# A change to a kernel

A Trainium2 kernel in raw Bass. Each change is traced through the code before it is run; then its result is given, and at the end why.

## The inputs

From the reference program:

~~~python
kernel_name = 'mk_adj_ffn_d1_adj_r2_e0c368'
~~~

The reference program's inputs, by name, type and shape:

~~~text
x: float32 [128, 64, 128]
adj: float32 [64, 64]
L0_gnn_W1: float32 [256, 128]
L0_gnn_b1: float32 [256]
L0_gnn_g1: float32 [256]
L0_gnn_be1: float32 [256]
L0_gnn_W2: float32 [128, 256]
L0_gnn_b2: float32 [128]
L0_gnn_g2: float32 [128]
L0_gnn_be2: float32 [128]
L0_ffn_router_w: float32 [8, 128]
L0_ffn_w1: float32 [8, 341, 128]
L0_ffn_w2: float32 [8, 128, 341]
L0_ffn_w3: float32 [8, 341, 128]
~~~

## The kernel

This version passes the check below. Parts that the changes do not touch are left out, as marked.

~~~python
import concourse.bass as bass
from concourse import mybir
from contextlib import ExitStack
P = 128
B, N, C = 128, 64, 128
TOK = B * N
T = TOK // P
GT = 4
GR = T // GT
GC = GT * P
QT = T // 4
HID = 256
HALVES = HID // P
E, TOPK, HF = 8, 2, 341
EPS = 1e-5
ACT_TILES = 2
CHUNKS = (20, 32, 12)
RING = 8
UNIT = 2
UNITS = RING // UNIT
SLOTS = tuple(-(-(TOPK * nt + E - 1) // RING) * RING for nt in CHUNKS)
NS = sum(SLOTS)
ROW = C + 1
HA = 342
HB = 2 * HF - HA
PAD = 512 - HA
KC = 114
KJ = (KC, KC, HF - 2 * KC)
def build(nc, x, adj, gw1, gw2, gvec, rw, w13, w2, out):
    f32, f32r, i32 = mybir.dt.float32, mybir.dt.float32r, mybir.dt.int32
    ACT, ALU, AX = mybir.ActivationFunctionType, mybir.AluOpType, mybir.AxisListType.X
    ds = bass.ds
    V, S = nc.vector, nc.scalar
    chunk0 = [sum(CHUNKS[:c]) for c in range(len(CHUNKS))]
    slot0 = [sum(SLOTS[:c]) for c in range(len(CHUNKS))]
    NTX, NSX = max(CHUNKS), max(SLOTS)
    G = [t // GT for t in chunk0] + [GR]
    MID = (G[1] + G[2]) // 2
    PARTS = ((0, G[1]), (G[1], MID), (MID, G[2]), (G[2], GR))
    sent = [nc.dram_tensor(f"sent{c}", [s * P, ROW], f32, kind="Internal").ap() for c, s in enumerate(SLOTS)]
    back = [nc.dram_tensor(f"back{c}", [s * P, C], f32, kind="Internal").ap() for c, s in enumerate(SLOTS)]
    with ExitStack() as ctx:
        def sb(name, shape, dt=f32):
            return ctx.enter_context(nc.sbuf_tensor(name, shape, dt))
        def sem(name):
            return ctx.enter_context(nc.semaphore(name))
        xs = sb("xs", [P, T, C])
        big = sb("big", [P, 2 * TOK + T])
        hid = [big[:, h * TOK:(h + 1) * TOK] for h in range(HALVES)]
        gout = hid[0]
        zrow = big[:, TOK:TOK + T * ROW].rearrange("p (t r) -> p t r", r=ROW)
        w13s = sb("w13s", [P, E * 2 * 2 * HF], f32r)
        w2s = sb("w2s", [KC, E * 3 * 2 * C], f32r)
        zTh, zTl = sb("zTh", [P, 2, P], f32r), sb("zTl", [P, 2, P], f32r)
# ... lines 55 to 57 left out
        def part(n):
            at[0] += n
            return arena[:, at[0] - n:at[0]]
# ... lines 61 to 65 left out
        zslot = part(RING * ROW).rearrange("p (s r) -> p s r", r=ROW)
# ... lines 67 to 69 left out
        ysl = part(RING * C).rearrange("p (s c) -> p s c", c=C)
        zTr = part(2 * GC).rearrange("p (b n) -> p b n", b=2)
        at[0] = lists_at
        tmp = [part(E * NTX) for _ in range(5)]
        pair = [part(TOPK * E * NTX), arena[:, lists_at:lists_at + TOPK * E * NTX]]
        so_e, slot_cmp = tmp[4][0:1, 0:NSX], arena[0:1, lists_at:lists_at + 4 * E * NTX]
        ran = part(E * NTX + 1)
        ident, ones = sb("ident", [P, P]), sb("ones", [P, P])
        blk, ahat = sb("blk", [P, P]), sb("ahat", [P, P])
        gw1s, gw2s = sb("gw1s", [P, HID]), sb("gw2s", [P, HALVES, C])
        vec, rws = sb("vec", [P, 9]), sb("rws", [P, E])
        b1, g1, be1 = vec[:, 0:2], vec[:, 2:4], vec[:, 4:6]
        b2, g2, be2 = vec[:, 6:7], vec[:, 7:8], vec[:, 8:9]
        zero = sb("zero", [P, ROW])
        st6 = sb("st6", [P, T, 6])
        hst = sb("hst", [P, HALVES, GR * 6])
        ost = sb("ost", [P, GR * 6])
        mean, rstd, nmr = sb("mean", [P, T]), sb("rstd", [P, T]), sb("nmr", [P, T])
        rv, rs, rt = sb("rv", [P, T]), sb("rs", [P, T]), sb("rt", [P, T])
        mv = sb("mv", [P, HALVES, 2])
# ... lines 90 to 94 left out
        idx = sb("idx", [P, TOPK, T], i32)
# ... lines 96 to 100 left out
        before = sb("before", [P, P])
        ps = ctx.enter_context(nc.psum_tensor("ps", [P, 8, 512], f32))
# ... lines 103 to 110 left out
        psz = ps[:, 4, 0:P]
        psh = ps[0:KC, 5, 0:3 * P]
        psy = [ps[:, b, 0:2 * C] for b in (6, 7)]
        x_in = [sem(f"x_in{q}") for q in range(4)]
        adj_in, par_in = sem("adj_in"), sem("par_in")
        stage13_in, stage2_in = sem("stage13_in"), sem("stage2_in")
        zeroed = sem("zeroed")
        consts, cleared = sem("consts"), sem("cleared")
        split = sem("split")
        stat_ok = sem("stat_ok")
        dseq = sem("dseq")
        root_in, root_out = sem("root_in"), sem("root_out")
        adj_col, adj_sc, adj_T, adj_ok = sem("adj_col"), sem("adj_sc"), sem("adj_T"), sem("adj_ok")
# ... lines 124 to 132 left out
        v2_ok, sel_ok, rank_mm = sem("v2_ok"), sem("sel_ok"), sem("rank_mm")
        routed, etab_ok = sem("routed"), sem("etab_ok")
        sent_k0, sent_k1 = [sem(f"sent_k0_{h}") for h in range(2)], sem("sent_k1")
        regate = sem("regate")
        slot_in = [sem(f"slot_in{u}") for u in range(UNITS)]
        slot_out = [sem(f"slot_out{u}") for u in range(UNITS)]
        zT_mm, zh_ok, zl_ok = sem("zT_mm"), sem("zh_ok"), sem("zl_ok")
        h13_mm, silu_ok, h_ok = sem("h13_mm"), sem("silu_ok"), sem("h_ok")
        hT_mm, hTh_ok, hTl_ok = sem("hT_mm"), sem("hTh_ok"), sem("hTl_ok")
        y_mm, y_lo, y_ev = sem("y_mm"), sem("y_lo"), sem("y_ev")
        got_k0, got_k1 = [sem(f"got_k0_{h}") for h in range(2)], sem("got_k1")
        stored = sem("stored")
        block = ctx.enter_context(nc.Block())
        @block.sync
        def _(sp):
            xv = x.rearrange("(t p) c -> p t c", p=P)
            def load_x(q):
                sp.dma_start(xs[:, q * QT:(q + 1) * QT, :], xv[:, q * QT:(q + 1) * QT, :]).then_inc(x_in[q], 16)
            sp.dma_start(blk[0:N, 0:N], adj).then_inc(adj_in, 16)
            sp.dma_start(blk[N:P, N:P], adj).then_inc(adj_in, 16)
            load_x(0)
            sp.dma_start(gw1s[:, :], gw1).then_inc(par_in, 16)
            sp.dma_start(vec[:, :], gvec).then_inc(par_in, 16)
            for q in range(1, 4):
                load_x(q)
            sp.dma_start(gw2s[:, :, :], gw2.rearrange("(h p) o -> p h o", p=P)).then_inc(par_in, 16)
            sp.dma_start(rws[:, :], rw).then_inc(par_in, 16)
            with sp.Fori(0, E) as e:
                sp.wait_ge(split, e * 4 + 1)
                sp.dma_start(st13, w13[:, ds(e * (2 * HF), 2 * HF)]).then_inc(stage13_in, 16)
                sp.dma_start(st2[0:KC, :].rearrange("p (j c) -> p j c", j=3)[:, 0:2, :],
                             w2[ds(e * HF, 2 * KC), :].rearrange("(j p) c -> p j c", p=KC)).then_inc(stage2_in, 16)
                sp.dma_start(st2[0:KJ[2], 2 * C:3 * C], w2[ds(e * HF + 2 * KC, KJ[2]), :]).then_inc(stage2_in, 16)
            def step(src, u, src_row, dst, dst_row, done):
                if done is not None:
                    sp.wait_ge(y_ev, done)
                if dst is not None:
                    sp.dma_start(dst[ds(dst_row, UNIT * P), :].rearrange("(s p) c -> p s c", p=P),
                                 ysl[:, UNIT * u:UNIT * u + UNIT, :]).then_inc(slot_out[u], 16)
                if src is not None:
                    sp.dma_start(zslot[:, UNIT * u:UNIT * u + UNIT, :],
                                 src[ds(src_row, UNIT * P), :].rearrange("(s p) c -> p s c", p=P)).then_inc(slot_in[u], 16)
            for c in range(len(CHUNKS)):
                sp.wait_ge(sent_k1, 16 * (chunk0[c] + CHUNKS[c]))
                for u in range(UNITS):
                    n = slot0[c] // UNIT + u
                    step(sent[c], u, u * UNIT * P,
                         back[c - 1] if c else None, (SLOTS[c - 1] - RING + u * UNIT) * P if c else None,
                         UNIT * (n - UNITS + 1) if c else None)
                with sp.Fori(1, SLOTS[c] // RING) as r:
                    for u in range(UNITS):
                        step(sent[c], u, r * (RING * P) + u * UNIT * P,
                             back[c], r * (RING * P) + (u * UNIT - RING) * P,
                             r * RING + (slot0[c] + u * UNIT - RING + UNIT))
            for u in range(UNITS):
                step(None, u, None, back[-1], (SLOTS[-1] - RING + u * UNIT) * P, NS - RING + (u + 1) * UNIT)
            ov = out.rearrange("(t p) c -> p t c", p=P)
            for c, nt in enumerate(CHUNKS):
                sp.wait_ge(got_k1, 16 * (chunk0[c] + nt))
                tiles = slice(chunk0[c], chunk0[c] + nt)
                sp.dma_start(ov[:, tiles, :], xs[:, tiles, :]).then_inc(stored, 16)
            sp.wait_ge(stored, 16 * len(CHUNKS))
        @block.gpsimd
        def _(gp):
            gp.memset(blk[0:N, N:P], 0.0).then_inc(cleared, 1)
            gp.memset(blk[N:P, 0:N], 0.0).then_inc(cleared, 1)
            gp.wait_ge(cleared, 2)
            gp.memset(st2, 0.0).then_inc(split, 1)
            gp.memset(zero[:, :], 0.0).then_inc(consts, 1)
            gp.memset(ident[:, :], 0.0).then_inc(consts, 1)
            gp.memset(ones[:, :], 1.0).then_inc(consts, 1)
            gp.iota(revi[:, :], [[-1, E]], base=E, channel_multiplier=0).then_inc(consts, 1)
            gp.iota(soi, [[1, NSX]], base=0, channel_multiplier=0).then_inc(consts, 1)
            gp.wait_ge(consts, 5)
            gp.affine_select(out=ident[:, :], in_=ident[:, :], compare_op=ALU.not_equal, fill=1.0,
                             base=0, pattern=[[-1, P]], channel_multiplier=1).then_inc(consts, 1)
            gp.affine_select(out=before[:, :], in_=zero[:, 0:P], compare_op=ALU.is_gt, fill=-1.0,
                             base=0, pattern=[[1, P]], channel_multiplier=-1).then_inc(consts, 1)
            gp.tensor_copy(rev[:, :], revi[:, :]).then_inc(consts, 1)
            gp.tensor_copy(so[:, :], soi).then_inc(consts, 1)
            with gp.Fori(0, E) as e:
                gp.wait_ge(stage13_in, e * 16 + 16)
                hi, lo = ds(e * (4 * HF), 2 * HF), ds(e * (4 * HF) + 2 * HF, 2 * HF)
# ... lines 216 to 219 left out
                parts = w2s[:, ds(e * (6 * C), 6 * C)].rearrange("p (j b c) -> p j b c", j=3, b=2)
                raw = st2[0:KC, :].rearrange("p (j c) -> p j c", j=3)
                gp.tensor_copy(parts[:, :, 0, :], raw).then_inc(split, 1)
                gp.wait_ge(split, e * 4 + 4)
                gp.tensor_tensor(parts[:, :, 1, :], raw, parts[:, :, 0, :].bitcast(f32), ALU.subtract).then_inc(split, 1)
            for c, s in enumerate(SLOTS):
                gp.dma_start(sent[c].rearrange("(p s) r -> p s r", p=P),
                             zero[:, :].unsqueeze(1).broadcast_to([P, s, ROW])).then_inc(zeroed, 16)
            gp.wait_ge(zeroed, 16 * len(CHUNKS))
            halves = [((t0, t0 + nt // 2), (t0 + nt // 2, t0 + nt)) for t0, nt in zip(chunk0, CHUNKS)]
            done0, got0 = [0, 0], [0, 0]
            for c, nt in enumerate(CHUNKS):
                gp.wait_ge(routed, c + 1)
                for k in range(TOPK):
                    for h, (a, b) in enumerate(halves[c]):
                        if k:
                            gp.wait_ge(sent_k0[h], 16 * done0[h])
                            gp.tensor_copy(zrow[:, a:b, C], gate2[:, a:b]).then_inc(regate, 1)
                            gp.wait_ge(regate, 2 * c + h + 1)
                        else:
                            done0[h] += b - a
                        for t in range(a, b):
                            gp.indirect_dma_start(sent[c], bass.IndirectOffsetOnAxis(idx[:, k, t:t + 1], 0),
                                                  zrow[:, t, :], None).then_inc(sent_k1 if k else sent_k0[h], 16)
            for c, nt in enumerate(CHUNKS):
                for u in range(UNITS):
                    gp.wait_ge(slot_out[u], 16 * ((slot0[c] + SLOTS[c]) // RING))
                for k in range(TOPK):
                    for h, (a, b) in enumerate(halves[c]):
                        if k:
                            gp.wait_ge(got_k0[h], 16 * got0[h])
                        else:
                            got0[h] += b - a
                        for t in range(a, b):
                            gp.indirect_dma_start(xs[:, t, :], None, back[c],
                                                  bass.IndirectOffsetOnAxis(idx[:, k, t:t + 1], 0),
                                                  compute_op=ALU.add).then_inc(got_k1 if k else got_k0[h], 16)
        @block.scalar
        def _(act):
            roots = [0]
            def root(cols):
                roots[0] += 1
                act.wait_ge(root_in, roots[0])
                S.activation(rs[:, cols], rv[:, cols], ACT.Sqrt).then_inc(root_out, 1)
            root(slice(0, 1))
            def ln_tile(g):
                if g >= 2 * QT // GT:
                    act.wait_ge(agg_mm, g - 2 * QT // GT + 1)
                for t in range((g + 1) * GT - ACT_TILES, (g + 1) * GT):
                    ins = S.activation(fring[:, t % (2 * QT), :], xs[:, t, :], ACT.Identity,
                                       bias=nmr[:, t:t + 1], scale=rstd[:, t:t + 1])
                ins.then_inc(f_act, 1)
            def agg_out(g, b, first=False):
                act.wait_ge(agg_mm, g + 1)
                if not first:
                    act.wait_ge(hid_mm, g * 2 - 2)
                S.activation(aggT[:, b, :], psA[b], ACT.Copy).then_inc(agg_ev, 1)
            def hid_out(g, b):
                for h in range(HALVES):
                    act.wait_ge(hid_mm, g * 2 + (h + 1))
                    S.activation(hid[h][:, ds(g * GC, GC)], psH[b][:, h, :], ACT.Identity,
                                 bias=b1[:, h:h + 1]).then_inc(hid_ev, 1)
            G1 = QT // GT
            root(slice(0, QT))
            act.wait_ge(nmr_ok, 1)
            for g in range(G1):
                ln_tile(g)
            act.wait_ge(par_in, 64)
            for g in range(GR):
                if g == G1 - 1:
                    root(slice(QT, T))
                    act.wait_ge(nmr_ok, 2)
                    ln_tile(g + 1)
                    ln_tile(g + 2)
# ... lines 294 to 300 left out
            root(slice(0, 2))
            act.wait_ge(bn1_ok, 1)
            with act.Fori(0, GR) as g:
                for h in range(HALVES):
                    S.activation(hid[h][:, ds(g * GC, GC)], hid[h][:, ds(g * GC, GC)], ACT.Relu,
                                 bias=bnsh[:, h:h + 1], scale=bnsc[:, h:h + 1]).then_inc(relu_ok, 1)
            root(slice(0, 1))
            act.wait_ge(bn2_ok, 1)
            def bn_apply(c):
                for g in range(chunk0[c] // GT, (chunk0[c] + CHUNKS[c]) // GT):
                    a = gout[:, g * GC:(g + 1) * GC]
                    S.activation(a, a, ACT.Identity, bias=bnsh[:, 2:3], scale=bnsc[:, 2:3]).then_inc(bnout, 1)
            def zr_out(g):
                act.wait_ge(zr_mm, g + 1)
                if g >= 2:
                    act.wait_ge(logit_mm, g - 1)
                S.activation(zTr[:, g % 2, :], psZ[g % 2], ACT.Copy).then_inc(zr_ev, 1)
            def scales(c):
                root(slice(chunk0[c], chunk0[c] + CHUNKS[c]))
            def exps(c):
                act.wait_ge(ex_in, c + 1)
                S.activation(tmp[1][:, 0:E * CHUNKS[c]], tmp[0][:, 0:E * CHUNKS[c]], ACT.Exp).then_inc(ex_out, 1)
                act.wait_ge(v2_ok, c + 1)
                S.activation(sm[:, 3, 0:CHUNKS[c]], sm[:, 2, 0:CHUNKS[c]], ACT.Exp).then_inc(ex_out, 1)
            def scales(p):
                root(slice(PARTS[p][0] * GT, PARTS[p][1] * GT))
            def pair_rows(p, exps_of=None):
                g0, g1 = PARTS[p]
                act.wait_ge(nmr_ok, 2 + p + 1)
                for g in range(g0, g1):
                    for t in range(g * GT, (g + 1) * GT - 1):
# ... lines 332 to 350 left out
            exps(2)
            def z_hi(g, i):
                act.wait_ge(zT_mm, g + 1)
                S.activation(zTh[:, i % 2, :], psz, ACT.Copy).then_inc(zh_ok, 1)
            def silu(g, i):
                act.wait_ge(h13_mm, g + 1)
                S.activation(sil[:, i % 2, :], ps13[i % 2][:, 0:HF], ACT.Silu).then_inc(silu_ok, 1)
            def hT_hi(g, i):
                act.wait_ge(hT_mm, g + 1)
                S.activation(hTh[:, i % 2, :], psh, ACT.Copy).then_inc(hTh_ok, 1)
            def y_low(g, i, used):
                act.wait_ge(y_mm, g + 1)
                if used is not None and i % UNIT == 0:
                    act.wait_ge(slot_out[i // UNIT], used)
                S.activation(ysl[:, i, :], psy[i % 2][:, C:2 * C], ACT.Copy, scale=zslot[:, i, C:ROW]).then_inc(y_lo, 1)
            z_hi(0, 0)
            for g in range(2 * RING):
                z_hi(g + 1, g + 1)
                silu(g, g)
                if g >= 1:
                    hT_hi(g - 1, g - 1)
                if g >= 2:
                    y_low(g - 2, (g - 2) % RING, 16 if g - 2 >= RING else None)
            with act.Fori(2, NS // RING - 1) as r:
                for i in range(RING):
                    g = r * RING + i
                    z_hi(g + 1, i + 1)
                    silu(g, i)
                    hT_hi(g - 1, i - 1)
                    y_low(g - 2, (i - 2) % RING, r * 16 if i >= 2 else r * 16 - 16)
            for i in range(RING + 2):
                g = NS - RING + i
                if i < RING - 1:
                    z_hi(g + 1, i + 1)
                if i < RING:
                    silu(g, i)
                if i < RING + 1:
                    hT_hi(g - 1, i - 1)
                y_low(g - 2, (i - 2) % RING, 16 * ((g - 2) // RING))
        @block.vector
        def _(dve):
            seq, roots, seen = [0], [0], [0]
            def link(ins):
                seq[0] += 1
                ins.then_inc(dseq, 1)
                dve.wait_ge(dseq, seq[0])
            def stats(groups):
                seen[0] += groups
                dve.wait_ge(stat_ok, seen[0])
            def rsqrt(dst, cols):
                roots[0] += 1
                a = rv[:, cols]
                dve.wait_ge(root_out, roots[0])
                link(V.reciprocal(dst, rs[:, cols]))
                link(V.tensor_tensor(rt[:, cols], dst, dst, ALU.mult))
                link(V.tensor_tensor(rt[:, cols], rt[:, cols], a, ALU.mult))
                link(V.tensor_scalar(rt[:, cols], rt[:, cols], -0.5, 1.5, ALU.mult, ALU.add))
                link(V.tensor_tensor(dst, dst, rt[:, cols], ALU.mult))
            dve.wait_ge(consts, 9)
            dve.wait_ge(cleared, 2)
            dve.wait_ge(adj_in, 32)
            link(V.tensor_tensor(blk[:, :], blk[:, :], ident[:, :], ALU.add))
            V.tensor_reduce(deg[:, 0:1], blk[:, :], AX, ALU.add).then_inc(adj_sc, 1)
            link(V.tensor_tensor(ahat[:, :], blk[:, :], ident[:, :], ALU.mult))
            link(V.tensor_reduce(deg[:, 1:2], ahat[:, :], AX, ALU.add))
            link(V.tensor_tensor(deg[:, 2:3], deg[:, 0:1], deg[:, 1:2], ALU.subtract))
            dve.wait_ge(adj_col, 1)
            V.tensor_tensor(rv[:, 0:1], psA[0][:, 0:1], deg[:, 2:3], ALU.add).then_inc(root_in, 1)
            rsqrt(deg[:, 3:4], slice(0, 1))
            V.tensor_scalar(blk[:, :], blk[:, :], deg[:, 3:4], None, ALU.mult).then_inc(adj_sc, 1)
            dve.wait_ge(adj_T, 1)
            V.tensor_scalar(ahat[:, :], psA[1][:, 0:P], deg[:, 3:4], None, ALU.mult).then_inc(adj_ok, 1)
            def ln_stats(t0, n):
                cols = slice(t0, t0 + n)
                s = st6[:, cols, :]
                link(V.tensor_tensor(rs[:, cols], s[:, :, 1], s[:, :, 4], ALU.subtract))
                link(V.tensor_tensor(rt[:, cols], rs[:, cols], rs[:, cols], ALU.mult))
                link(V.tensor_tensor(mean[:, cols], s[:, :, 1], s[:, :, 4], ALU.add))
                link(V.tensor_scalar(mean[:, cols], mean[:, cols], 0.5, None, ALU.mult))
                link(V.tensor_tensor(rv[:, cols], s[:, :, 2], s[:, :, 5], ALU.add))
                link(V.tensor_scalar(rv[:, cols], rv[:, cols], 1.0 / C, EPS, ALU.mult, ALU.add))
                V.scalar_tensor_tensor(rv[:, cols], rt[:, cols], 0.25, rv[:, cols], ALU.mult, ALU.add).then_inc(root_in, 1)
            def ln_scales(t0, n):
                cols = slice(t0, t0 + n)
                ln_stats(t0, n)
                rsqrt(rstd[:, cols], cols)
                V.scalar_tensor_tensor(nmr[:, cols], mean[:, cols], -1.0, rstd[:, cols], ALU.mult, ALU.mult).then_inc(nmr_ok, 1)
            def x_stats(q):
                dve.wait_ge(x_in[q], 16)
                for t in range(q * QT, (q + 1) * QT):
                    ins = V.bn_stats(st6[:, t, :], xs[:, t, :])
                ins.then_inc(stat_ok, 1)
            def ln_group(g):
                if g >= 2 * QT // GT:
                    dve.wait_ge(agg_mm, g - 2 * QT // GT + 1)
                for t in range(g * GT, (g + 1) * GT - ACT_TILES):
                    ins = V.tensor_scalar(fring[:, t % (2 * QT), :], xs[:, t, :],
                                          mean[:, t:t + 1], rstd[:, t:t + 1], ALU.subtract, ALU.mult)
                ins.then_inc(f_ready, 1)
            def hid_stats(g):
                for h in range(HALVES):
                    dve.wait_ge(hid_ev, g * 2 + h + 1)
                    ins = V.bn_stats(hst[:, h, g * 6:(g + 1) * 6], hid[h][:, g * GC:(g + 1) * GC])
                ins.then_inc(stat_ok, 1)
# ... lines 455 to 469 left out
            def bn_finish(n, gamma, beta, at, done):
                V.tensor_scalar(rv[:, 0:n], mv[:, 0:n, 1], EPS, None, ALU.add).then_inc(root_in, 1)
                rsqrt(rstd[:, 0:n], slice(0, n))
                link(V.tensor_tensor(bnsc[:, at:at + n], rstd[:, 0:n], gamma, ALU.mult))
                link(V.tensor_tensor(rt[:, 0:n], mv[:, 0:n, 0], bnsc[:, at:at + n], ALU.mult))
                V.tensor_tensor(bnsh[:, at:at + n], beta, rt[:, 0:n], ALU.subtract).then_inc(done, 1)
# ... lines 476 to 478 left out
            def gout_out(g, b):
                dve.wait_ge(out_mm, g + 1)
                a = gout[:, ds(g * GC, GC)]
                V.tensor_scalar(a, psA[b], b2, None, ALU.add).then_inc(out_ev, 1)
                dve.wait_ge(out_ev, g + 1)
                V.bn_stats(ost[:, ds(g * 6, 6)], a).then_inc(stat_ok, 1)
# ... lines 485 to 490 left out
            def residuals(p):
                g0, g1 = PARTS[p]
                for g in range(g0, g1):
                    dve.wait_ge(outT_mm, g + 1)
                    a = xs[:, g * GT:(g + 1) * GT, :].rearrange("p t c -> p (t c)")
                    V.tensor_tensor(a, psT[g % 3], a, ALU.add).then_inc(x2_ok, 1)
                    if g > g0:
                        row_stats(g - 1)
                row_stats(g1 - 1).then_inc(stat_ok, 1)
                stats(1)
            def row_stats(g):
                dve.wait_ge(x2_ok, g + 1)
                for t in range(g * GT, (g + 1) * GT):
                    ins = V.bn_stats(st6[:, t, :], xs[:, t, :])
                return ins
            def route(c):
# ... lines 507 to 519 left out
                V.tensor_tensor(et(d), lg.rearrange("p t e -> p e t"), over_e(mx), ALU.subtract).then_inc(ex_in, 1)
                dve.wait_ge(ex_in, c + 1)
                link(V.scalar_tensor_tensor(et(key), et(d), 0.0, over_t(rev[:, :]), ALU.is_equal, ALU.mult))
                link(V.tensor_reduce(k1, te(key), AX, ALU.max))
                link(V.tensor_tensor(et(m1), over_t(rev[:, :]), over_e(k1), ALU.is_equal))
                link(V.scalar_tensor_tensor(pf, m1, -1e30, d, ALU.mult, ALU.add))
                V.tensor_reduce(v2, te(pf), AX, ALU.max).then_inc(v2_ok, 1)
                dve.wait_ge(v2_ok, c + 1)
                link(V.tensor_tensor(et(key), et(pf), over_e(v2), ALU.is_equal))
                link(V.tensor_tensor(et(key), et(key), over_t(rev[:, :]), ALU.mult))
                link(V.tensor_reduce(k1, te(key), AX, ALU.max))
                link(V.tensor_tensor(et(m2), over_t(rev[:, :]), over_e(k1), ALU.is_equal))
                V.tensor_tensor(both, m1, m2, ALU.add).then_inc(sel_ok, 1)
                dve.wait_ge(ex_out, 2 * c + 2)
                link(V.tensor_reduce(s, te(ex), AX, ALU.add))
                link(V.scalar_tensor_tensor(den, s, 1e-9, e2, ALU.mult, ALU.add))
# ... lines 536 to 541 left out
                starts = ran[:, 0:n].rearrange("p (e t) -> p e t", t=nt)[:, :, 0]
                dve.wait_ge(rank_mm, c + 1)
                link(V.tensor_tensor_scan(ran[:, 1:n + 1], ones[:, 0:1].broadcast_to([P, n]), tot, 0.0, ALU.mult, ALU.add))
                link(V.tensor_tensor(cn, ends, starts, ALU.subtract))
# ... lines 546 to 552 left out
                with nc.allow_low_precision(reason="places are whole numbers below 2**24"):
# ... lines 554 to 556 left out
                    V.tensor_reduce(idx[:, :, t0:t0 + nt], places.rearrange("p k (e t) -> p k t e", t=nt),
                                    AX, ALU.add).then_inc(routed, 1)
                dve.wait_ge(routed, c + 1)
                cmp = slot_cmp[:, 0:E * ns].rearrange("p (s e) -> p s e", e=E)
                link(V.tensor_tensor(cmp, so[0:1, 0:ns].unsqueeze(2).broadcast_to([1, ns, E]),
                                     cum[0:1, :].unsqueeze(1).broadcast_to([1, ns, E]), ALU.is_ge))
                link(V.tensor_reduce(so_e[:, 0:ns], cmp, AX, ALU.add))
                V.tensor_scalar(etab[0:1, slot0[c]:slot0[c] + ns], so_e[:, 0:ns], float(E - 1), None, ALU.min).then_inc(etab_ok, 1)
            link(V.memset(ran[:, 0:1], 0.0))
            def pair_rows(p):
                g0, g1 = PARTS[p]
                residuals(p)
                ln_scales(g0 * GT, (g1 - g0) * GT)
                for t in range(g0 * GT + GT - 1, g1 * GT, GT):
                    V.tensor_scalar(zrow[:, t, 0:C], xs[:, t, :], mean[:, t:t + 1], rstd[:, t:t + 1],
                                    ALU.subtract, ALU.mult).then_inc(z_dve, 1)
# ... lines 573 to 578 left out
            route(2)
            dve.wait_ge(etab_ok, len(CHUNKS))
            link(V.memset(hsl[:, :, HF:3 * KC], 0.0))
            def z_lo(g, i):
                dve.wait_ge(zh_ok, g + 1)
                V.tensor_tensor(zTl[:, i % 2, :], psz, zTh[:, i % 2, :].bitcast(f32), ALU.subtract).then_inc(zl_ok, 1)
            def gated(g, i):
                dve.wait_ge(silu_ok, g + 1)
                V.tensor_tensor(hsl[:, i % 2, 0:HF], ps13[i % 2][:, HF:2 * HF], sil[:, i % 2, :], ALU.mult).then_inc(h_ok, 1)
            def hT_lo(g, i):
                dve.wait_ge(hTh_ok, g + 1)
                V.tensor_tensor(hTl[:, i % 2, :], psh, hTh[:, i % 2, :].bitcast(f32), ALU.subtract).then_inc(hTl_ok, 1)
            def y_out(g, i):
                dve.wait_ge(y_lo, g + 1)
                V.scalar_tensor_tensor(ysl[:, i, :], psy[i % 2][:, 0:C], zslot[:, i, C:ROW], ysl[:, i, :],
                                       ALU.mult, ALU.add).then_inc(y_ev, 1)
            z_lo(0, 0)
            for g in range(RING):
                z_lo(g + 1, g + 1)
                gated(g, g)
                if g >= 1:
# ... lines 600 to 612 left out
                    z_lo(g + 1, i + 1)
                if i < RING:
                    gated(g, i)
                if i < RING + 1:
                    hT_lo(g - 1, i - 1)
                y_out(g - 2, (i - 2) % RING)
        @block.tensor
        def _(pe):
            mm = nc.tensor.matmul
            dve_sc = [0]
            pe.wait_ge(adj_sc, 1)
            mm(psA[0][:, 0:1], blk[:, :], ones[:, 0:1], start=True, stop=True).then_inc(adj_col, 1)
            pe.wait_ge(adj_sc, 2)
            nc.tensor.transpose(psA[1][:, 0:P], blk[:, :], ident[:, :]).then_inc(adj_T, 1)
            pe.wait_ge(adj_ok, 1)
            pe.wait_ge(par_in, 64)
            def agg(g, b, ring, first=False):
                pe.wait_ge(f_ready, g + 1)
                pe.wait_ge(f_act, g + 1)
                if not first:
                    pe.wait_ge(agg_ev, g - 1)
                for u in range(GT):
                    ins = mm(psA[b][:, u * P:(u + 1) * P], fring[:, ring + u, :], ahat[:, :], start=True, stop=True)
                ins.then_inc(agg_mm, 1)
            def hidden(g, b, first=False):
                pe.wait_ge(agg_ev, g + 1)
                if not first:
                    pe.wait_ge(hid_ev, g * 2 - 2)
                for h in range(HALVES):
                    mm(psH[b][:, h, :], gw1s[:, h * P:(h + 1) * P], aggT[:, b, :], start=True, stop=True).then_inc(hid_mm, 1)
            agg(0, 0, 0, True)
            for g in range(GR):
# ... lines 645 to 647 left out
            def graph_out(g, b):
                pe.wait_ge(out_ev, g - 1)
                for h in range(HALVES):
                    pe.wait_ge(relu_ok, g * 2 + (h + 1))
                    ins = mm(psA[b], gw2s[:, h, :], hid[h][:, ds(g * GC, GC)], start=(h == 0), stop=(h == HALVES - 1))
                ins.then_inc(out_mm, 1)
# ... lines 654 to 658 left out
            with pe.Fori(1, GR // 2) as j:
                graph_out(j * 2, 0)
                graph_out(j * 2 + 1, 1)
            def back_to_rows(*groups):
                for g in range(*groups):
                    pe.wait_ge(bnout, g + 1)
                    if g >= 3:
                        pe.wait_ge(x2_ok, g - 2)
                    for u in range(GT):
                        ins = nc.tensor.transpose(psT[g % 3][:, u * P:(u + 1) * P],
                                                  gout[:, g * GC + u * P:g * GC + (u + 1) * P], ident[:, :])
                    ins.then_inc(outT_mm, 1)
            def z_cols(g, b, first=False):
                pe.wait_ge(z_ok, g + 1)
                pe.wait_ge(z_dve, g + 1)
                if not first:
                    pe.wait_ge(zr_ev, g - 1)
                for u in range(GT):
                    ins = nc.tensor.transpose(psZ[b][:, u * P:(u + 1) * P], zrow[:, g * GT + u, 0:C], ident[:, :])
                ins.then_inc(zr_mm, 1)
            def logits(g, b, c):
                pe.wait_ge(zr_ev, g + 1)
                for u in range(GT):
                    ins = mm(psL[c % 2][:, ds((g * GT + (u - chunk0[c])) * E, E)], zTr[:, b, u * P:(u + 1) * P],
                             rws[:, :], start=True, stop=True)
                ins.then_inc(logit_mm, 1)
            def ranks(c):
                n = E * CHUNKS[c]
                pe.wait_ge(sel_ok, c + 1)
                if c:
                    pe.wait_ge(routed, c)
                mm(psR[:, 0:n], before[:, :], tmp[3][:, 0:n], start=True, stop=True)
                mm(psR[:, n:2 * n], ones[:, :], tmp[3][:, 0:n], start=True, stop=True).then_inc(rank_mm, 1)
            def columns(p, c, rows=None, ranks_of=None):
                g0, g1 = PARTS[p]
# ... lines 694 to 714 left out
            def zT(g, i, turn, first=False):
                if not first:
                    pe.wait_ge(zl_ok, g)
                if i % UNIT == 0:
                    pe.wait_ge(slot_in[i // UNIT], turn)
                nc.tensor.transpose(psz, zslot[:, i, 0:C], ident[:, :]).then_inc(zT_mm, 1)
            def w13_at(e, part, c0, n):
                return w13s[:, ds(e * (4 * HF) + (part * 2 * HF + c0), n)]
            def w2_at(e, j, k):
                return w2s[0:k, ds(e * (6 * C) + j * 2 * C, 2 * C)]
            def h13(g, i, e):
                b = i % 2
                cols = ((ps13[b][:, 0:HA], 0, HA), (ps13[b][:, HA:2 * HF], HA, HB))
                for z, part, st, sp_ in ((zTh, 0, True, False), (zTh, 1, False, False), (zTl, 0, False, True)):
                    for o, c0, n in cols:
                        ins = mm(o, z[:, b, :], w13_at(e, part, c0, n), start=st, stop=sp_)
                ins.then_inc(h13_mm, 1)
            def hT(g, i, first=False):
                pe.wait_ge(h_ok, g + 1)
                if not first:
                    pe.wait_ge(hTl_ok, g)
                for j in range(3):
                    ins = nc.tensor.transpose(psh[:, j * P:(j + 1) * P], hsl[:, i % 2, j * KC:(j + 1) * KC], ident[:, :])
                ins.then_inc(hT_mm, 1)
            def y(g, i, e, first=False):
                if not first:
                    pe.wait_ge(y_ev, g - 1)
                for j, k in enumerate(KJ):
                    for h in (hTh, hTl):
                        ins = mm(psy[i % 2], h[0:k, i % 2, j * P:(j + 1) * P], w2_at(e, j, k),
                                 start=(j == 0 and h is hTh), stop=(j == 2 and h is hTl))
                ins.then_inc(y_mm, 1)
            def experts(g, n):
                return nc.values_load_multi_w_load_instructions(
                    etab[0:1, ds(g, n)], engines=(mybir.EngineType.PE,), min_val=0, max_val=E - 1,
                    skip_runtime_bounds_check_because="the table is clamped to E - 1 and counts from 0")[1]
            def addresses(e, e2):
                if e is not None:
                    for part in range(2):
                        for c0, n in ((0, HA), (HA, HB)):
                            pe.lower_ap(w13_at(e, part, c0, n))
                if e2 is not None:
                    for j, k in enumerate(KJ):
                        pe.lower_ap(w2_at(e2, j, k))
# ... lines 759 to 768 left out
            HR = RING // 2
# ... lines 770 to 800 left out
def kernel(x, adj, L0_gnn_W1, L0_gnn_b1, L0_gnn_g1, L0_gnn_be1, L0_gnn_W2, L0_gnn_b2, L0_gnn_g2, L0_gnn_be2,
# ... lines 802 to 822 left out
    args = [nc.dram_tensor(k, v.shape, mybir.dt.from_np(v.dtype), kind="ExternalInput").ap() for k, v in arrays.items()]
    out = nc.dram_tensor("out_rows", (TOK, C), mybir.dt.float32, kind="ExternalOutput").ap()
# ... lines 825 to 828 left out
~~~

## The check

Each version is built for the chip and then run in the instruction-level simulator with its race detector on. The run must end, and the outputs must be finite and agree with the reference within bounds. A version can fail by a data race, a semaphore race, a deadlock, NaN or inf, wrong values, a read of memory that it has not written, or a refusal by the build. The simulator fills memory that was never written with NaN and refuses most reads of bytes that still belong to an earlier tile.

## Change 1, to the kernel above

~~~diff
--- before.py
+++ after.py
@@ -20,7 +20,7 @@
 UNITS = RING // UNIT
 SLOTS = tuple(-(-(TOPK * nt + E - 1) // RING) * RING for nt in CHUNKS)
 NS = sum(SLOTS)
-ROW = C + 1
+ROW = C + 2
 HA = 342
 HB = 2 * HF - HA
 PAD = 512 - HA
@@ -38,14 +38,16 @@
     MID = (G[1] + G[2]) // 2
     PARTS = ((0, G[1]), (G[1], MID), (MID, G[2]), (G[2], GR))
     sent = [nc.dram_tensor(f"sent{c}", [s * P, ROW], f32, kind="Internal").ap() for c, s in enumerate(SLOTS)]
-    back = [nc.dram_tensor(f"back{c}", [s * P, C], f32, kind="Internal").ap() for c, s in enumerate(SLOTS)]
+    back = nc.dram_tensor("back", [SLOTS[0] * P, C], f32, kind="Internal").ap()
+    home = [None] + [nc.dram_tensor(f"home{c}", [(TOPK * CHUNKS[c] + 1) * P, C], f32, kind="Internal").ap()
+                     for c in range(1, len(CHUNKS))]
     with ExitStack() as ctx:
         def sb(name, shape, dt=f32):
             return ctx.enter_context(nc.sbuf_tensor(name, shape, dt))
         def sem(name):
             return ctx.enter_context(nc.semaphore(name))
         xs = sb("xs", [P, T, C])
-        big = sb("big", [P, 2 * TOK + T])
+        big = sb("big", [P, 2 * TOK + 2 * T])
         hid = [big[:, h * TOK:(h + 1) * TOK] for h in range(HALVES)]
         gout = hid[0]
         zrow = big[:, TOK:TOK + T * ROW].rearrange("p (t r) -> p t r", r=ROW)
@@ -74,13 +76,16 @@
         pair = [part(TOPK * E * NTX), arena[:, lists_at:lists_at + TOPK * E * NTX]]
         so_e, slot_cmp = tmp[4][0:1, 0:NSX], arena[0:1, lists_at:lists_at + 4 * E * NTX]
         ran = part(E * NTX + 1)
+        def home_of(g):
+            return big[:, (g - G[1]) * GT * TOPK * C:(g - G[1] + 1) * GT * TOPK * C].rearrange(
+                "p (t k c) -> p t k c", k=TOPK, c=C)
         ident, ones = sb("ident", [P, P]), sb("ones", [P, P])
         blk, ahat = sb("blk", [P, P]), sb("ahat", [P, P])
         gw1s, gw2s = sb("gw1s", [P, HID]), sb("gw2s", [P, HALVES, C])
         vec, rws = sb("vec", [P, 9]), sb("rws", [P, E])
         b1, g1, be1 = vec[:, 0:2], vec[:, 2:4], vec[:, 4:6]
         b2, g2, be2 = vec[:, 6:7], vec[:, 7:8], vec[:, 8:9]
-        zero = sb("zero", [P, ROW])
+        blank = sb("blank", [P, ROW])
         st6 = sb("st6", [P, T, 6])
         hst = sb("hst", [P, HALVES, GR * 6])
         ost = sb("ost", [P, GR * 6])
@@ -114,7 +119,7 @@
         x_in = [sem(f"x_in{q}") for q in range(4)]
         adj_in, par_in = sem("adj_in"), sem("par_in")
         stage13_in, stage2_in = sem("stage13_in"), sem("stage2_in")
-        zeroed = sem("zeroed")
+        zeroed, blanked = sem("zeroed"), sem("blanked")
         consts, cleared = sem("consts"), sem("cleared")
         split = sem("split")
         stat_ok = sem("stat_ok")
@@ -136,11 +141,14 @@
         regate = sem("regate")
         slot_in = [sem(f"slot_in{u}") for u in range(UNITS)]
         slot_out = [sem(f"slot_out{u}") for u in range(UNITS)]
+        slot_home = [sem(f"slot_home{u}") for u in range(UNITS)]
         zT_mm, zh_ok, zl_ok = sem("zT_mm"), sem("zh_ok"), sem("zl_ok")
         h13_mm, silu_ok, h_ok = sem("h13_mm"), sem("silu_ok"), sem("h_ok")
         hT_mm, hTh_ok, hTl_ok = sem("hT_mm"), sem("hTh_ok"), sem("hTl_ok")
         y_mm, y_lo, y_ev = sem("y_mm"), sem("y_lo"), sem("y_ev")
         got_k0, got_k1 = [sem(f"got_k0_{h}") for h in range(2)], sem("got_k1")
+        dest_ok, summed, added = sem("dest_ok"), sem("summed"), sem("added")
+        home_in = {g: sem(f"home_in{g}") for g in range(G[1], GR)}
         stored = sem("stored")
         block = ctx.enter_context(nc.Block())
         @block.sync
@@ -163,42 +171,65 @@
                 sp.dma_start(st2[0:KC, :].rearrange("p (j c) -> p j c", j=3)[:, 0:2, :],
                              w2[ds(e * HF, 2 * KC), :].rearrange("(j p) c -> p j c", p=KC)).then_inc(stage2_in, 16)
                 sp.dma_start(st2[0:KJ[2], 2 * C:3 * C], w2[ds(e * HF + 2 * KC, KJ[2]), :]).then_inc(stage2_in, 16)
-            def step(src, u, src_row, dst, dst_row, done):
-                if done is not None:
-                    sp.wait_ge(y_ev, done)
-                if dst is not None:
-                    sp.dma_start(dst[ds(dst_row, UNIT * P), :].rearrange("(s p) c -> p s c", p=P),
-                                 ysl[:, UNIT * u:UNIT * u + UNIT, :]).then_inc(slot_out[u], 16)
-                if src is not None:
-                    sp.dma_start(zslot[:, UNIT * u:UNIT * u + UNIT, :],
-                                 src[ds(src_row, UNIT * P), :].rearrange("(s p) c -> p s c", p=P)).then_inc(slot_in[u], 16)
-            for c in range(len(CHUNKS)):
+            def load(c, u, row):
+                sp.dma_start(zslot[:, UNIT * u:UNIT * u + UNIT, :],
+                             sent[c][ds(row, UNIT * P), :].rearrange("(s p) r -> p s r", p=P)).then_inc(slot_in[u], 16)
+            def store_back(u, row, done):
+                sp.wait_ge(y_ev, done)
+                sp.dma_start(back[ds(row, UNIT * P), :].rearrange("(s p) c -> p s c", p=P),
+                             ysl[:, UNIT * u:UNIT * u + UNIT, :]).then_inc(slot_out[u], 16)
+            def rows_sent(c):
                 sp.wait_ge(sent_k1, 16 * (chunk0[c] + CHUNKS[c]))
+            RP = RING * P
+            rows_sent(0)
+            for u in range(UNITS):
+                load(0, u, u * UNIT * P)
+            with sp.Fori(1, SLOTS[0] // RING) as r:
                 for u in range(UNITS):
-                    n = slot0[c] // UNIT + u
-                    step(sent[c], u, u * UNIT * P,
-                         back[c - 1] if c else None, (SLOTS[c - 1] - RING + u * UNIT) * P if c else None,
-                         UNIT * (n - UNITS + 1) if c else None)
-                with sp.Fori(1, SLOTS[c] // RING) as r:
-                    for u in range(UNITS):
-                        step(sent[c], u, r * (RING * P) + u * UNIT * P,
-                             back[c], r * (RING * P) + (u * UNIT - RING) * P,
-                             r * RING + (slot0[c] + u * UNIT - RING + UNIT))
+                    store_back(u, r * RP + (u * UNIT - RING) * P, r * RING + (u * UNIT + UNIT - RING))
+                    load(0, u, r * RP + u * UNIT * P)
+            rows_sent(1)
             for u in range(UNITS):
-                step(None, u, None, back[-1], (SLOTS[-1] - RING + u * UNIT) * P, NS - RING + (u + 1) * UNIT)
+                store_back(u, (SLOTS[0] - RING + u * UNIT) * P, SLOTS[0] - RING + u * UNIT + UNIT)
+                load(1, u, u * UNIT * P)
+            with sp.Fori(1, SLOTS[1] // RING) as r:
+                for u in range(UNITS):
+                    sp.wait_ge(slot_home[u], r * 32)
+                    load(1, u, r * RP + u * UNIT * P)
+            rows_sent(2)
             ov = out.rearrange("(t p) c -> p t c", p=P)
-            for c, nt in enumerate(CHUNKS):
-                sp.wait_ge(got_k1, 16 * (chunk0[c] + nt))
-                tiles = slice(chunk0[c], chunk0[c] + nt)
-                sp.dma_start(ov[:, tiles, :], xs[:, tiles, :]).then_inc(stored, 16)
-            sp.wait_ge(stored, 16 * len(CHUNKS))
+            def store(g, groups=1):
+                sp.dma_start(ov[:, g * GT:(g + groups) * GT, :], xs[:, g * GT:(g + groups) * GT, :]).then_inc(stored, 16)
+            def load_home(g, c):
+                rows = home[c][(g - G[c]) * GT * TOPK * P:(g + 1 - G[c]) * GT * TOPK * P, :]
+                sp.dma_start(home_of(g), rows.rearrange("(t p k) c -> p t k c", p=P, k=TOPK)).then_inc(home_in[g], 16)
+            for r in range(SLOTS[2] // RING):
+                for u in range(UNITS):
+                    sp.wait_ge(slot_home[u], 32 * (SLOTS[1] // RING + r))
+                    load(2, u, r * RP + u * UNIT * P)
+                    n = r * UNITS + u - UNITS
+                    if 0 <= n < G[2] - G[1]:
+                        load_home(G[1] + n, 1)
+            sp.wait_ge(got_k1, 16 * CHUNKS[0])
+            store(0, G[1])
+            for g in range(G[1], G[2]):
+                sp.wait_ge(added, g - G[1] + 1)
+                store(g)
+            for u in range(UNITS):
+                sp.wait_ge(slot_home[u], 32 * ((NS - SLOTS[0]) // RING))
+            for g in range(G[2], GR):
+                load_home(g, 2)
+            for g in range(G[2], GR):
+                sp.wait_ge(added, g - G[1] + 1)
+                store(g)
+            sp.wait_ge(stored, 16 * (1 + GR - G[1]))
         @block.gpsimd
         def _(gp):
             gp.memset(blk[0:N, N:P], 0.0).then_inc(cleared, 1)
             gp.memset(blk[N:P, 0:N], 0.0).then_inc(cleared, 1)
             gp.wait_ge(cleared, 2)
             gp.memset(st2, 0.0).then_inc(split, 1)
-            gp.memset(zero[:, :], 0.0).then_inc(consts, 1)
+            gp.memset(blank[:, :], 0.0).then_inc(consts, 1)
             gp.memset(ident[:, :], 0.0).then_inc(consts, 1)
             gp.memset(ones[:, :], 1.0).then_inc(consts, 1)
             gp.iota(revi[:, :], [[-1, E]], base=E, channel_multiplier=0).then_inc(consts, 1)
@@ -206,7 +237,7 @@
             gp.wait_ge(consts, 5)
             gp.affine_select(out=ident[:, :], in_=ident[:, :], compare_op=ALU.not_equal, fill=1.0,
                              base=0, pattern=[[-1, P]], channel_multiplier=1).then_inc(consts, 1)
-            gp.affine_select(out=before[:, :], in_=zero[:, 0:P], compare_op=ALU.is_gt, fill=-1.0,
+            gp.affine_select(out=before[:, :], in_=blank[:, 0:P], compare_op=ALU.is_gt, fill=-1.0,
                              base=0, pattern=[[1, P]], channel_multiplier=-1).then_inc(consts, 1)
             gp.tensor_copy(rev[:, :], revi[:, :]).then_inc(consts, 1)
             gp.tensor_copy(so[:, :], soi).then_inc(consts, 1)
@@ -223,8 +254,12 @@
                 gp.wait_ge(split, e * 4 + 4)
                 gp.tensor_tensor(parts[:, :, 1, :], raw, parts[:, :, 0, :].bitcast(f32), ALU.subtract).then_inc(split, 1)
             for c, s in enumerate(SLOTS):
-                gp.dma_start(sent[c].rearrange("(p s) r -> p s r", p=P),
-                             zero[:, :].unsqueeze(1).broadcast_to([P, s, ROW])).then_inc(zeroed, 16)
+                gp.wait_ge(zeroed, 16 * c)
+                gp.iota(blank[:, C + 1:ROW].bitcast(i32), [[0, 1]], base=TOPK * CHUNKS[c] * P,
+                        channel_multiplier=1).then_inc(blanked, 1)
+                gp.wait_ge(blanked, c + 1)
+                gp.dma_start(sent[c].rearrange("(s p) r -> p s r", p=P),
+                             blank[:, :].unsqueeze(1).broadcast_to([P, s, ROW])).then_inc(zeroed, 16)
             gp.wait_ge(zeroed, 16 * len(CHUNKS))
             halves = [((t0, t0 + nt // 2), (t0 + nt // 2, t0 + nt)) for t0, nt in zip(chunk0, CHUNKS)]
             done0, got0 = [0, 0], [0, 0]
@@ -235,25 +270,45 @@
                         if k:
                             gp.wait_ge(sent_k0[h], 16 * done0[h])
                             gp.tensor_copy(zrow[:, a:b, C], gate2[:, a:b]).then_inc(regate, 1)
-                            gp.wait_ge(regate, 2 * c + h + 1)
                         else:
                             done0[h] += b - a
+                        gp.iota(zrow[:, a:b, C + 1].bitcast(i32), [[TOPK * P, b - a]],
+                                base=(a - chunk0[c]) * TOPK * P + k, channel_multiplier=TOPK).then_inc(dest_ok, 1)
+                        if k:
+                            gp.wait_ge(regate, 2 * c + h + 1)
+                        gp.wait_ge(dest_ok, 4 * c + 2 * k + h + 1)
                         for t in range(a, b):
                             gp.indirect_dma_start(sent[c], bass.IndirectOffsetOnAxis(idx[:, k, t:t + 1], 0),
                                                   zrow[:, t, :], None).then_inc(sent_k1 if k else sent_k0[h], 16)
-            for c, nt in enumerate(CHUNKS):
-                for u in range(UNITS):
-                    gp.wait_ge(slot_out[u], 16 * ((slot0[c] + SLOTS[c]) // RING))
-                for k in range(TOPK):
-                    for h, (a, b) in enumerate(halves[c]):
-                        if k:
-                            gp.wait_ge(got_k0[h], 16 * got0[h])
-                        else:
-                            got0[h] += b - a
-                        for t in range(a, b):
-                            gp.indirect_dma_start(xs[:, t, :], None, back[c],
-                                                  bass.IndirectOffsetOnAxis(idx[:, k, t:t + 1], 0),
-                                                  compute_op=ALU.add).then_inc(got_k1 if k else got_k0[h], 16)
+            gathers = [(k, h, t) for k in range(TOPK) for h, (a, b) in enumerate(halves[0]) for t in range(a, b)]
+            def scatter(i, c, y_count):
+                gp.wait_ge(y_ev, y_count)
+                gp.indirect_dma_start(home[c], bass.IndirectOffsetOnAxis(zslot[:, i, C + 1:ROW].bitcast(i32), 0),
+                                      ysl[:, i, :], None, bounds_check=TOPK * CHUNKS[c] * P - 1,
+                                      oob_is_err=False).then_inc(slot_home[i // UNIT], 16)
+            for n in range(SLOTS[1]):
+                if n == RING:
+                    for u in range(UNITS):
+                        gp.wait_ge(slot_out[u], 16 * (SLOTS[0] // RING))
+                scatter(n % RING, 1, slot0[1] + n + 1)
+                if RING <= n < RING + len(gathers):
+                    k, h, t = gathers[n - RING]
+                    if k and t == halves[0][h][0]:
+                        gp.wait_ge(got_k0[h], 16 * (halves[0][h][1] - halves[0][h][0]))
+                    gp.indirect_dma_start(xs[:, t, :], None, back, bass.IndirectOffsetOnAxis(idx[:, k, t:t + 1], 0),
+                                          compute_op=ALU.add).then_inc(got_k1 if k else got_k0[h], 16)
+            for n in range(SLOTS[2]):
+                scatter(n % RING, 2, slot0[2] + n + 1)
+                if n >= RING and n - RING < 2 * (G[2] - G[1]):
+                    g, step = G[1] + (n - RING) // 2, (n - RING) % 2
+                    y = home_of(g)
+                    if step == 0:
+                        gp.wait_ge(home_in[g], 16)
+                        gp.tensor_tensor(y[:, :, 0, :], y[:, :, 0, :], y[:, :, 1, :], ALU.add).then_inc(summed, 1)
+                    else:
+                        gp.wait_ge(summed, g - G[1] + 1)
+                        a = xs[:, g * GT:(g + 1) * GT, :]
+                        gp.tensor_tensor(a, a, y[:, :, 0, :], ALU.add).then_inc(added, 1)
         @block.scalar
         def _(act):
             roots = [0]
@@ -358,26 +413,33 @@
             def hT_hi(g, i):
                 act.wait_ge(hT_mm, g + 1)
                 S.activation(hTh[:, i % 2, :], psh, ACT.Copy).then_inc(hTh_ok, 1)
-            def y_low(g, i, used):
+            R0 = SLOTS[0] // RING
+            def y_low(g, i, turn, by_pool=False):
                 act.wait_ge(y_mm, g + 1)
-                if used is not None and i % UNIT == 0:
-                    act.wait_ge(slot_out[i // UNIT], used)
-                S.activation(ysl[:, i, :], psy[i % 2][:, C:2 * C], ACT.Copy, scale=zslot[:, i, C:ROW]).then_inc(y_lo, 1)
-            z_hi(0, 0)
-            for g in range(2 * RING):
-                z_hi(g + 1, g + 1)
-                silu(g, g)
-                if g >= 1:
-                    hT_hi(g - 1, g - 1)
-                if g >= 2:
-                    y_low(g - 2, (g - 2) % RING, 16 if g - 2 >= RING else None)
-            with act.Fori(2, NS // RING - 1) as r:
+                if i % UNIT == 0 and by_pool:
+                    act.wait_ge(slot_home[i // UNIT], turn * 32 - R0 * 32)
+                elif i % UNIT == 0 and not (isinstance(turn, int) and turn == 0):
+                    act.wait_ge(slot_out[i // UNIT], turn * 16)
+                S.activation(ysl[:, i, :], psy[i % 2][:, C:2 * C], ACT.Copy, scale=zslot[:, i, C:C + 1]).then_inc(y_lo, 1)
+            def turn(r, old=False, new=False):
                 for i in range(RING):
                     g = r * RING + i
                     z_hi(g + 1, i + 1)
                     silu(g, i)
-                    hT_hi(g - 1, i - 1)
-                    y_low(g - 2, (i - 2) % RING, r * 16 if i >= 2 else r * 16 - 16)
+                    if i or not (isinstance(r, int) and r == 0):
+                        hT_hi(g - 1, i - 1)
+                    if i >= 2:
+                        y_low(g - 2, i - 2, r, new)
+                    elif not (isinstance(r, int) and r == 0):
+                        y_low(g - 2, i + RING - 2, r - 1, old)
+            z_hi(0, 0)
+            turn(0)
+            turn(1)
+            with act.Fori(2, R0 + 1) as r:
+                turn(r)
+            turn(R0 + 1, old=False, new=True)
+            with act.Fori(R0 + 2, NS // RING - 1) as r:
+                turn(r, old=True, new=True)
             for i in range(RING + 2):
                 g = NS - RING + i
                 if i < RING - 1:
@@ -386,7 +448,7 @@
                     silu(g, i)
                 if i < RING + 1:
                     hT_hi(g - 1, i - 1)
-                y_low(g - 2, (i - 2) % RING, 16 * ((g - 2) // RING))
+                y_low(g - 2, (i - 2) % RING, (g - 2) // RING, True)
         @block.vector
         def _(dve):
             seq, roots, seen = [0], [0], [0]
@@ -590,7 +652,7 @@
                 V.tensor_tensor(hTl[:, i % 2, :], psh, hTh[:, i % 2, :].bitcast(f32), ALU.subtract).then_inc(hTl_ok, 1)
             def y_out(g, i):
                 dve.wait_ge(y_lo, g + 1)
-                V.scalar_tensor_tensor(ysl[:, i, :], psy[i % 2][:, 0:C], zslot[:, i, C:ROW], ysl[:, i, :],
+                V.scalar_tensor_tensor(ysl[:, i, :], psy[i % 2][:, 0:C], zslot[:, i, C:C + 1], ysl[:, i, :],
                                        ALU.mult, ALU.add).then_inc(y_ev, 1)
             z_lo(0, 0)
             for g in range(RING):
@@ -616,6 +678,13 @@
                 if i < RING + 1:
                     hT_lo(g - 1, i - 1)
                 y_out(g - 2, (i - 2) % RING)
+            dve.wait_ge(added, G[2] - G[1])
+            for g in range(G[2], GR):
+                y = home_of(g)
+                dve.wait_ge(home_in[g], 16)
+                link(V.tensor_tensor(y[:, :, 0, :], y[:, :, 0, :], y[:, :, 1, :], ALU.add))
+                a = xs[:, g * GT:(g + 1) * GT, :]
+                V.tensor_tensor(a, a, y[:, :, 0, :], ALU.add).then_inc(added, 1)
         @block.tensor
         def _(pe):
             mm = nc.tensor.matmul
~~~

### Trace

1. The diff in order.
- `ROW` goes 129 → 130: touches `sent`, `zrow`, `zslot`, `zero`.
- `back` becomes one tensor of `SLOTS[0] * P` rows. New DRAM `home[1]`, `home[2]` have `(TOPK * CHUNKS[c] + 1) * P` rows.
- `big` grows to `2 * TOK + 2 * T`. `home_of(g)` is a view of `big`. `zero` is renamed `blank`.
- New semaphores: `blanked`, `slot_home[4]`, `dest_ok`, `summed`, `added`, `home_in[5..15]`.
- SP: new load, store and home-load sequence.
- Pool: the blank fill carries a destination, iotas write `zrow[..., C + 1]`, and scatters to `home`, gathers of chunk 0 and adds follow.
- ACT: ring turns rewritten, waits on `slot_home`. DVE: gate read `C:C + 1`, final adds for groups 13..15.

2. Constants. T=64, GR=16, `chunk0`=(0,20,52), G=[0,5,13,16], `SLOTS`=(48,72,32), `slot0`=(0,48,120), NS=152, so 6, 9 and 4 ring turns, 19 in all; R0=6. `zrow` ends at 8192+64*130=16512, and `big` has 16384+128=16512 columns. Growth is 256 B in `big`, 32 B in `zslot`, 4 B in `blank`. The arena size and total cannot be formed (lines 55 to 57 left out), and growth is small.

3. Blank fill. Is `blank` overwritten while a fill DMA reads it? `gp.wait_ge(zeroed, 16 * c)` precedes each iota: 0, 16, 32, with one fill in flight. `gp.wait_ge(blanked, c + 1)` orders iota before DMA. The memset of `blank` precedes `wait_ge(consts, 5)`, and the `affine_select` reads only columns 0:128 while the iota writes column 129. Row s*128+p gets destination 2*CHUNKS[c]*128+p, for c=1 8192+p, consistent with the loads' `(s p)` order. Every column of every sent row is written.

4. Destinations on real rows. The iota gives (t-chunk0)*256 + 2p + k. For chunk 1 this spans 0..8191 once each; for chunk 2, 0..3071. Does the k=1 iota overwrite a column that a k=0 send still reads? `gp.wait_ge(sent_k0[h], 16 * done0[h])` stands in front of it. `dest_ok` waits are 4c+2k+h+1: 1,2,3,4 then 5..; one increment each. The regate wait still comes before the sends. Column C+1 is disjoint from gate column C. The old `hid[1]` data under `zrow` was consumed before bn2, hence before `routed`. The integer passes through f32 buffers only by DMA, which copies bytes without a cast. Closed.

5. SP chunk 0. r=1,u=0: `store_back(0, 0, 2)`, then load. r=5,u=3: y_ev ≥ 40, rows (40-2)*128. After `rows_sent(1)`: stores at y_ev 42..48, then `load(1,u)`. `slot_out[u]` gets 5+1=6 increments, 96. y_ev covers ACT's and DVE's reads of `zslot`, and PE's zT came earlier. `rows_sent(1)` waits for 832 on a semaphore that chunk 2's sends also increment, but neither that wait nor the order of those sends is altered by the diff; what changed is that each send now follows one more completed iota.

6. SP chunk 1, r=1..8: `slot_home[u]` ≥ 32r. Two scatters per unit and turn give 32. Could a later scatter fill in for an unfinished one? The next turn's scatter on unit u needs y_ev of a slot that is loaded only after this wait, so only full completions reach the count. The DMA page of the Trainium skill warns about two DMAs in flight on one semaphore; here the wait asks for the whole sum of all issued. The scatter also reads its index from `zslot[:, i, C + 1:ROW]`, so reloading `zslot` must wait for it, and this wait does.

7. Does `zslot`'s index belong to the right slot at the scatter? Pool waits y_ev ≥ 48+n+1, which follows load → `slot_in` → PE transpose → ACT → DVE. For n=0, 49; for n=71, 120; chunk 2 ends at 152. Total y_ev is 152.

8. ACT. turn(0): no wait for i≥2, and i<2 skips y_low. turn(1): i<2 finishes turn 0's slots 6,7 with no wait; i≥2 waits `slot_out` ≥ 16. Fori 2..6: new slots wait 16r, up to 96 at turn 6, which is the last back store. turn(7, old=False, new=True): its i=0 does slot 6 of turn 6 with `slot_out[3]` ≥ 96; new slots wait `slot_home` ≥ 7*32-192=32. Fori 8..17: old waits (r-1)*32-192, first 32, right for turn 7's slot 6. Tail: g-2=142 gives turn 17, 352; turn 18 gives 384, and 13 turns supply 416. Parity: r*8+i keeps (i±1)%2 for z_hi and hT_hi. The y_low operations number 152. Each `ysl` overwrite follows its store or scatter.

9. Scatter legality. The index is i32 [P,1] like `idx[:, k, t:t + 1]`, issued from Pool, which the skill names for indirect DMAs. Blank rows have index ≥ 8192 (or 3072), above `bounds_check` 8191 (3071), and `oob_is_err=False` drops them. Even undropped they would fall in the spare 128 rows, unique per partition. Real rows are unique, as the DMA page requires. Whether a dropped row still leaves the completion increment at 16 is not stated by the Trainium skill; the increment goes with the DMA, not a row.

10. Chunk 0 gathers. 40 gathers at n=8..47, under 72. At n=8, Pool waits all `slot_out` ≥ 96, with SP's stores independent of that wait. k=1 begins at t=0 with `got_k0[0]` ≥ 160 and at t=10 with `got_k0[1]` ≥ 160, ten each. SP waits `got_k1` ≥ 320 and stores tiles 0:20. The accumulates never overlap on a tile.

11. Home loads for chunk 1. n=r*4+u-4 gives 0..7 at r=1,2. Are all chunk 1 scatters complete? At r=0, SP waited all four units at 288 = 9*32; a chunk 2 scatter needs the load behind that wait. `home[1]` rows read, 0..8191, were all written. `home_of(5..12)` lies in columns 0..8191, the old `gout`; its PE readers precede `x2_ok` → `routed` → sends → `rows_sent(2)`.

12. Is there a cycle between Pool and SP? Pool at n=8 has issued scatter 8, then waits `home_in[5]`; SP issues it once `slot_home[0]` ≥ 320, which needs chunk 2's n=0,1. g=8 at n=14 needs scatters 6,7. g=9 at n=16 needs 8,9; g=12 at n=22 needs 14,15. All are issued earlier. SP's r=3 waits need turn 2's scatters 16..23: unit 0 needs 16,17, which come after `home_in[9]`, already sent at r=2,u=0; unit 3 needs 22,23, past `home_in[12]`, issued at r=2,u=3. No cycle.

13. Pool adds. `summed` waits 1..8 order the sum before its cross-instruction read. `added` counts 8. The operands are SBUF f32, three free-pattern dims at most. `xs` tiles 20..51 have no other user after `routed`; each store waits its `added`.

14. Last groups. SP waits `slot_home[u]` ≥ 416, then loads `home_of(13..15)` into columns 8192..11263, over `zrow` tiles 0..23. Do sends still read those? `rows_sent(2)` demands 1024 on `sent_k1`, every k=1 send, and Pool waited for every k=0 send before those. DVE waits `added` ≥ 8 before adding to the same semaphore, so Pool and DVE increments are ordered and SP's waits 9..11 are unambiguous. `link` orders the sum before its read. `stored` = 16*12: one store plus 8 plus 3. Home 2 rows end at 3071.

15. Leftovers. `zslot[:, i, C:C + 1]` replaces both gate reads. The gate write in `route` is partly left out; it must use column C, which did not move. Semaphores grow by 19, and the printed ones stay below the 256 on the core, of which some are reserved.

16. Weighing. No fault was found. The riskiest new access is the scatter reading both `ysl` and its index in `zslot` while the ring is reused; it is closed by `sp.wait_ge(slot_home[u], r * 32)` and `act.wait_ge(slot_home[i // UNIT], turn * 32 - R0 * 32)`. Residual risk is in the unseen arena size and in dropped out-of-bounds rows. The forecast is a pass.

Verdict before the run: it passes the check (chance of passing: 81 in 100).

### Result

The version passed the check.

## Why change 1 passed

A near version failed with a semaphore race:

~~~text
SemaphoreRace: DVE (I-3179) waits for semaphore $184 last_in >= 16, which can be met by SP (I-290) (incremented it to 16) and also by SP (I-292) (incremented it to 48): on hardware the wait may pass after either.
~~~

From that version to this one:

~~~diff
--- before.py
+++ after.py
@@ -148,6 +148,6 @@
         y_mm, y_lo, y_ev = sem("y_mm"), sem("y_lo"), sem("y_ev")
         got_k0, got_k1 = [sem(f"got_k0_{h}") for h in range(2)], sem("got_k1")
-        dest_ok, home_in = sem("dest_ok"), sem("home_in")
-        summed, added, last_in = sem("summed"), sem("added"), sem("last_in")
+        dest_ok, summed, added = sem("dest_ok"), sem("summed"), sem("added")
+        home_in = {g: sem(f"home_in{g}") for g in range(G[1], GR)}
         stored = sem("stored")
         block = ctx.enter_context(nc.Block())
@@ -201,7 +201,7 @@
             def store(g, groups=1):
                 sp.dma_start(ov[:, g * GT:(g + groups) * GT, :], xs[:, g * GT:(g + groups) * GT, :]).then_inc(stored, 16)
-            def load_home(g, c, done):
+            def load_home(g, c):
                 rows = home[c][(g - G[c]) * GT * TOPK * P:(g + 1 - G[c]) * GT * TOPK * P, :]
-                sp.dma_start(home_of(g), rows.rearrange("(t p k) c -> p t k c", p=P, k=TOPK)).then_inc(done, 16)
+                sp.dma_start(home_of(g), rows.rearrange("(t p k) c -> p t k c", p=P, k=TOPK)).then_inc(home_in[g], 16)
             for r in range(SLOTS[2] // RING):
                 for u in range(UNITS):
@@ -210,5 +210,5 @@
                     n = r * UNITS + u - UNITS
                     if 0 <= n < G[2] - G[1]:
-                        load_home(G[1] + n, 1, home_in)
+                        load_home(G[1] + n, 1)
             sp.wait_ge(got_k1, 16 * CHUNKS[0])
             store(0, G[1])
@@ -219,5 +219,5 @@
                 sp.wait_ge(slot_home[u], 32 * ((NS - SLOTS[0]) // RING))
             for g in range(G[2], GR):
-                load_home(g, 2, last_in)
+                load_home(g, 2)
             for g in range(G[2], GR):
                 sp.wait_ge(added, g - G[1] + 1)
@@ -304,5 +304,5 @@
                     y = home_of(g)
                     if step == 0:
-                        gp.wait_ge(home_in, 16 * (g - G[1] + 1))
+                        gp.wait_ge(home_in[g], 16)
                         gp.tensor_tensor(y[:, :, 0, :], y[:, :, 0, :], y[:, :, 1, :], ALU.add).then_inc(summed, 1)
                     else:
@@ -682,5 +682,5 @@
             for g in range(G[2], GR):
                 y = home_of(g)
-                dve.wait_ge(last_in, 16 * (g - G[2] + 1))
+                dve.wait_ge(home_in[g], 16)
                 link(V.tensor_tensor(y[:, :, 0, :], y[:, :, 0, :], y[:, :, 1, :], ALU.add))
                 a = xs[:, g * GT:(g + 1) * GT, :]
~~~

The easiest place to break is the tail. SP issues `load_home(g, 2)` for groups 13, 14 and 15 with no wait between them, while DVE, once `added` has reached 8, starts on group 13 as soon as its rows have landed. What keeps it right is `home_in = {g: sem(f"home_in{g}") for g in range(G[1], GR)}` with `dve.wait_ge(home_in[g], 16)`: each semaphore gets one DMA's 16, so only that DMA can meet the wait.

In the near version all three loads incremented `last_in`, and DVE waited `16 * (g - G[2] + 1)`. The message shows the wait for 16 met by SP I-290 (to 16) or I-292 (to 48). These are likely the loads of groups 13 and 15. The Trainium skill's DMA page gives the rule: engines finish independently, so a later DMA's increments can fill an earlier one's count. It asks for one semaphore per in-flight slot.

The chunk 1 loads shared one `home_in` in the same way. SP's waits between them are on `slot_home`, not on the loads, so several can be in flight. The message does not name that pair. Scatters still share `slot_home[u]`; that holds because each wait asks for everything issued on that unit so far, and the unit's next scatter needs the load behind the wait.

On a chip. No chip run of this version is shown, and a pass in the simulator leaves that open.

The trace in hindsight. The forecast was right. Steps 6 and 8 carried it, with the full-sum waits on `slot_home` recounted (32 to 384), and steps 11, 12 and 14 covered the home loads. No step asked why each group has its own `home_in`; step 14 lists the three back-to-back loads without testing their completion counts, so the risk of the near version stayed unnamed.

Step 12 is false in a detail: "unit 0 needs 16,17, which come after `home_in[9]`" and "22,23, past `home_in[12]`". Scatters 16 and 22 are issued before those waits; only 17 and 23 follow. No cycle arises either way.

Steps 2, 9 and 15 leaned on left-out lines or an assumption. The pass settles space and dropped rows for build and simulator only.

To carry over. When a change issues several DMAs without waiting for each and a consumer waits for them one by one, check that each in-flight DMA has its own semaphore, or that every increment a wait does not count is ordered after that wait or after the increments it counts.
